# The copies that hold back the weight and constant loads in the depthwise-convolution channel loop

A Trainium2 kernel in Tile, reviewed for correctness before it was run.

## The reference

~~~python
import numpy as np
import jax
import jax.numpy as jnp
def _softmax(x, axis=-1):
    return jax.nn.softmax(x, axis=axis)
def _gelu(x):
    return jax.nn.gelu(x, approximate=True)
def _silu(x):
    return jax.nn.silu(x)
def _sigmoid(x):
    return jax.nn.sigmoid(x)
def _layernorm(x, axis=-1, eps=1e-5):
    m = jnp.mean(x, axis=axis, keepdims=True)
    v = jnp.var(x, axis=axis, keepdims=True)
    return (x - m) / jnp.sqrt(v + eps)
def _scatter_add(tgt, idx, src, axis=0):
    return tgt.at[idx].add(src)
def _segment_sum(src, seg, n):
    return jax.ops.segment_sum(src, seg, n)
kernel_name = 'mk_conv_seq_d2_conv_nchw384_93e2cc'
def setup_inputs(seed: int = 0):
    np.random.seed(seed)
    _w = jnp.asarray
    def _rec_inputs():
        import jax
        import jax.numpy as jnp
        _gk = jax.random.key(seed)
        x = 7.572e-06 + 1 * jax.random.normal(jax.random.fold_in(_gk, 1), (32, 384, 28, 28), jnp.float32)
        return x
    x = _rec_inputs()
    def _L0_conv_setup():
        import jax, jax.numpy as jnp
        import numpy as np
        C = 384
        H = 4 * C
        EPS_LN = 1e-06
        EPS_GRN = 1e-06
        key = jax.random.key(seed)
        ks = jax.random.split(key, 8)
        x = jax.random.normal(ks[0], (32, C, 28, 28), dtype=jnp.float32)
        dw_w = jax.random.normal(ks[1], (C, 1, 7, 7), dtype=jnp.float32) * 0.02
        dw_b = jnp.zeros((C,), dtype=jnp.float32)
        ln_g = jnp.ones((C,), dtype=jnp.float32)
        ln_b = jnp.zeros((C,), dtype=jnp.float32)
        w1 = jax.random.normal(ks[2], (C, H), dtype=jnp.float32) * 0.02
        b1 = jnp.zeros((H,), dtype=jnp.float32)
        grn_g = jnp.zeros((H,), dtype=jnp.float32)
        grn_b = jnp.zeros((H,), dtype=jnp.float32)
        w2 = jax.random.normal(ks[3], (H, C), dtype=jnp.float32) * 0.02
        b2 = jnp.zeros((C,), dtype=jnp.float32)
        return {'x': x, 'dw_w': dw_w, 'dw_b': dw_b, 'ln_g': ln_g, 'ln_b': ln_b, 'w1': w1, 'b1': b1, 'grn_g': grn_g, 'grn_b': grn_b, 'w2': w2, 'b2': b2}
    _L0_conv_all = _L0_conv_setup()
    _L0_conv_in = {k: v for k, v in _L0_conv_all.items() if k in ('dw_w', 'dw_b', 'ln_g', 'ln_b', 'w1', 'b1', 'grn_g', 'grn_b', 'w2', 'b2', )}
    del _L0_conv_all
    def _L1_conv_setup():
        import jax, jax.numpy as jnp
        import numpy as np
        B, C, H, W_SP = (32, 384, 64, 64)
        R = 8
        STD = 0.02
        key = jax.random.key(seed)
        ks = jax.random.split(key, 6)
        return {'x': jax.random.normal(ks[0], (B, C, H, W_SP), dtype=jnp.float32), 'W1': jax.random.normal(ks[1], (R, C), dtype=jnp.float32) * STD, 'W2_1': jax.random.normal(ks[2], (R, C // R), dtype=jnp.float32) * STD, 'W2_2': jax.random.normal(ks[3], (R,), dtype=jnp.float32) * STD, 'W3': jax.random.normal(ks[4], (R, C), dtype=jnp.float32) * STD, 'Wfc': jax.random.normal(ks[5], (C, 3 * R), dtype=jnp.float32) * STD}
    _L1_conv_all = _L1_conv_setup()
    _L1_conv_in = {k: v for k, v in _L1_conv_all.items() if k in ('W1', 'W2_1', 'W2_2', 'W3', 'Wfc', )}
    del _L1_conv_all
    return {
        "x": x,
        "L0_conv_dw_w": _L0_conv_in["dw_w"],
        "L0_conv_dw_b": _L0_conv_in["dw_b"],
        "L0_conv_ln_g": _L0_conv_in["ln_g"],
        "L0_conv_ln_b": _L0_conv_in["ln_b"],
        "L0_conv_w1": _L0_conv_in["w1"],
        "L0_conv_b1": _L0_conv_in["b1"],
        "L0_conv_grn_g": _L0_conv_in["grn_g"],
        "L0_conv_grn_b": _L0_conv_in["grn_b"],
        "L0_conv_w2": _L0_conv_in["w2"],
        "L0_conv_b2": _L0_conv_in["b2"],
        "L1_conv_W1": _L1_conv_in["W1"],
        "L1_conv_W2_1": _L1_conv_in["W2_1"],
        "L1_conv_W2_2": _L1_conv_in["W2_2"],
        "L1_conv_W3": _L1_conv_in["W3"],
        "L1_conv_Wfc": _L1_conv_in["Wfc"],
    }
def reference(x, L0_conv_dw_w, L0_conv_dw_b, L0_conv_ln_g, L0_conv_ln_b, L0_conv_w1, L0_conv_b1, L0_conv_grn_g, L0_conv_grn_b, L0_conv_w2, L0_conv_b2, L1_conv_W1, L1_conv_W2_1, L1_conv_W2_2, L1_conv_W3, L1_conv_Wfc):
    import jax
    import jax.numpy as jnp
    def _L0_conv_ref(x, dw_w, dw_b, ln_g, ln_b, w1, b1, grn_g, grn_b, w2, b2):
        import jax, jax.numpy as jnp
        import numpy as np
        C = 384
        H = 4 * C
        EPS_LN = 1e-06
        EPS_GRN = 1e-06
        residual = x
        y = jax.lax.conv_general_dilated(x, dw_w, window_strides=(1, 1), padding=[(3, 3), (3, 3)], dimension_numbers=('NCHW', 'OIHW', 'NCHW'), feature_group_count=C)
        y = y + dw_b[None, :, None, None]
        y = jnp.transpose(y, (0, 2, 3, 1))
        mu = jnp.mean(y, axis=-1, keepdims=True)
        var = jnp.mean(jnp.square(y - mu), axis=-1, keepdims=True)
        y = (y - mu) * jax.lax.rsqrt(var + EPS_LN) * ln_g + ln_b
        y = jnp.einsum('bhwc,cf->bhwf', y, w1) + b1
        y = jax.nn.gelu(y, approximate=False)
        gx = jnp.sqrt(jnp.sum(jnp.square(y), axis=(1, 2), keepdims=True))
        nx = gx / (jnp.mean(gx, axis=-1, keepdims=True) + EPS_GRN)
        y = grn_g * (y * nx) + grn_b + y
        y = jnp.einsum('bhwf,fc->bhwc', y, w2) + b2
        y = jnp.transpose(y, (0, 3, 1, 2))
        return residual + y
    def _L1_conv_ref(x, W1, W2_1, W2_2, W3, Wfc):
        import jax, jax.numpy as jnp
        import numpy as np
        B, C, H, W_SP = (32, 384, 64, 64)
        R = 8
        STD = 0.02
        b, c, h, w = x.shape
        r = W1.shape[0]
        avg = jnp.mean(x, axis=(2, 3))
        mx = jnp.max(x, axis=(2, 3))
        mn = jnp.min(x, axis=(2, 3))
        avg_out = avg @ W1.T
        max_out = jnp.einsum('brg,rg->br', mx.reshape(b, r, c // r), W2_1) * W2_2
        min_out = mn @ W3.T
        combined = jnp.concatenate([avg_out, max_out, min_out], axis=1)
        logits = combined @ Wfc.T
        return jax.nn.sigmoid(logits[:, :, None, None] + x)
    def _gn(v, G=32, eps=1e-5):
        B_, C_, H_, W_ = v.shape
        g = v.reshape(B_, G, C_ // G, H_, W_)
        m = jnp.mean(g, axis=(2, 3, 4), keepdims=True)
        s = jnp.var(g, axis=(2, 3, 4), keepdims=True)
        return ((g - m) / jnp.sqrt(s + eps)).reshape(v.shape)
    def _ln_c(v, eps=1e-6):
        m = jnp.mean(v, axis=1, keepdims=True)
        s = jnp.var(v, axis=1, keepdims=True)
        return (v - m) / jnp.sqrt(s + eps)
    def _ln_t(v, eps=1e-5):
        m = jnp.mean(v, axis=-1, keepdims=True)
        s = jnp.var(v, axis=-1, keepdims=True)
        return (v - m) / jnp.sqrt(s + eps)
    def _to_tokens(v):
        B_, C_, H_, W_ = v.shape
        return v.reshape(B_, C_, H_ * W_).transpose(0, 2, 1)
    def _from_tokens(t, like):
        B_, C_, H_, W_ = like.shape
        return t.transpose(0, 2, 1).reshape(B_, C_, H_, W_)
    x = _L0_conv_ref(x, L0_conv_dw_w, L0_conv_dw_b, L0_conv_ln_g, L0_conv_ln_b, L0_conv_w1, L0_conv_b1, L0_conv_grn_g, L0_conv_grn_b, L0_conv_w2, L0_conv_b2)
    x = _L1_conv_ref(x, L1_conv_W1, L1_conv_W2_1, L1_conv_W2_2, L1_conv_W3, L1_conv_Wfc)
    return x
~~~

## The kernel before

This version read memory that it had not written, or went out of bounds:

~~~text
RuntimeError: Attempt to read data for sbuf tensor yt_1_349 (id: 34) accessed memory that's uninitialized
~~~

Parts that the change does not touch are left out, as marked.

~~~python
from contextlib import ExitStack
import concourse.bass as bass
import concourse.tile as tile
from concourse import mybir
from concourse.masks import make_identity
from concourse._compat import with_exitstack
F32 = mybir.dt.float32
AF = mybir.ActivationFunctionType
ALU = mybir.AluOpType
AX = mybir.AxisListType
P = 128
C = 384
CB = C // P
FF = 4 * C
FB = FF // P
HW = 28
NT = HW * HW
NH = NT // 2
RH = HW // 2
R = 8
EPS = 1e-6
RW = 4
NJ = HW // RW
PW = P // RW
XC = 32
TC = 8
YC = 16
NB = P // XC
REACH = 3 * PW
MW = P + 2 * REACH
T0 = P - REACH
SN = 6 * PW + 7
S0 = T0 + REACH + P - 1 - 3 * PW - 3
FL = S0 + SN
YR = NJ * PW
SQ = 4
NQD = P // PW
FORMS = (
# ... lines 39 to 49 left out
UPSTEPS = (
# ... lines 51 to 66 left out
NS = len(UPSTEPS)
KT = FB // 3
SUMS = (
# ... lines 70 to 109 left out
STEPS = (
# ... lines 111 to 149 left out
SCALED = (1, 3, 2, 0)
ND = len(STEPS)
KD = FB // 4
NQ4 = NT // 4
SLOTS = 15
UD = 2
TURNED = 10
UG = 5
# ... lines 158 to 176 left out
):
    nc = tc.nc
    B = x.shape[0]
    N = NJ * B
    const = ctx.enter_context(tc.tile_pool(name="const", bufs=1))
    dram = ctx.enter_context(tc.tile_pool(name="dram", bufs=1, space=bass.MemoryType.DRAM))
    smp = ctx.enter_context(tc.tile_pool(name="smp", bufs=3))
    fs = [dram.tile([P + 1, FL], F32, name=f"fs_{cb}") for cb in range(CB)]
    NY = C // YC
    yd = dram.tile([P, C, YR], F32, name="yd")
    rsd = [dram.tile([P, YR], F32, name=f"rsd_{i}") for i in range(2)]
    u1d = dram.tile([KT, P, NS, P], F32, name="u1d")
    u2d = dram.tile([ND // UD, P, UD * KD * P], F32, name="u2d")
    ident = const.tile([P, P], F32, name="ident")
    make_identity(nc, ident)
    cv = const.tile([P, 5, CB], F32, name="cv")
    dwb_t, lng_t, lnb_t, b2_t, w21_t = (cv[:, i, :] for i in range(5))
    fv = const.tile([P, 3, FB], F32, name="fv")
    b1_t, gg_t, gb_t = (fv[:, i, :] for i in range(3))
    b1f = const.tile([P, FB], F32, name="b1f")
    ones_f = const.tile([P, P], F32, name="ones_f")
    nc.gpsimd.memset(ones_f, 1.0)
    NQ = 3 * CB
    gate = const.tile([P, NQ, R], F32, name="gate")
    fct = const.tile([P, CB, NQ, R], F32, name="fct")
    eps_t = const.tile([P, 1], F32, name="eps_t")
    nc.gpsimd.memset(eps_t, EPS)
    yip = ctx.enter_context(tc.tile_pool(name="yip", bufs=1))
    yis = {}
    ws = const.tile([P, CB * FF], F32, name="ws")
# ... lines 207 to 215 left out
    NA = len(FORMS) - 1
    room = const.tile([P, CB * NT + NA * NH], F32, name="room")
# ... lines 218 to 223 left out
    def load_y(b):
        yi = yis[b] = yip.tile([P, CB, NQD, YR], F32, tag="yi", name=f"yi_{b}")
        rb = rbs[b] = rbp.tile([P, NQD, YR], F32, tag="rb", name=f"rb_{b}")
# ... lines 227 to 245 left out
    def normed(b, cbs=range(CB)):
        if b not in accs:
            accs[b] = (
                xp.tile([P, CB, NT], F32, tag="x", name=f"acc_{b}") if b == 1 else room_acc
# ... lines 250 to 255 left out
    def affine(eng, out, in_, mul, add):
        if eng is nc.vector:
            eng.tensor_scalar(out, in_, mul, add, ALU.mult, ALU.add)
        else:
            eng.activation(out, in_, AF.Identity, bias=add, scale=mul)
    def forms_up(b, eng=nc.gpsimd):
        acc = accs.pop(b)
        o = feats[b] = {
# ... lines 264 to 283 left out
    with ExitStack() as one:
        tp = one.enter_context(tc.tile_pool(name="tp", bufs=1))
        xtp = one.enter_context(tc.tile_pool(name="xtp", bufs=2))
        ufp = one.enter_context(tc.tile_pool(name="ufp", bufs=3))
        ycp = one.enter_context(tc.tile_pool(name="ycp", bufs=2))
        psx = one.enter_context(tc.tile_pool(name="psx", bufs=3, space=bass.MemoryType.PSUM))
        psc = one.enter_context(tc.tile_pool(name="psc", bufs=4, space=bass.MemoryType.PSUM))
        sqp = one.enter_context(tc.tile_pool(name="sqp", bufs=2))
        scr = yip.tile([P, CB, NQD, YR], F32, tag="yi", name="scr")
        scr = scr.rearrange("p k q n -> p (k q n)")
        nscr = 0
        def scratch(shape, parts=P):
            nonlocal nscr
            n = 1
            for d in shape:
                n *= d
            t = scr[:parts, nscr : nscr + n]
            nscr += n
            if len(shape) == 1:
                return t
            names = "abc"[: len(shape)]
            return t.rearrange(
                f"p ({' '.join(names)}) -> p {' '.join(names)}", **dict(zip(names, shape))
            )
        dww = scratch([CB, 49])
        nc.sync.dma_start(dww, dw_w.rearrange("(cb p) t -> p cb t", p=P))
        tab = ws[:, : CB * FL].rearrange("p (cb m) -> p cb m", m=FL)
        dwb = tp.tile([P, C], F32, name="dwb")
# ... lines 312 to 317 left out
        tmat = [tp.tile([P, TC, FL], F32, name=f"tmat_{i}") for i in range(NT2)]
# ... lines 319 to 329 left out
        NK = C // TC
        def load_t(s, parts=1):
            base = fs[s * TC // P]
            n = TC // parts
            for i in range(parts):
                nc.sync.dma_start(
                    tmat[s % NT2][:, i * n : (i + 1) * n, :].rearrange("p c m -> p (c m)"),
                    bass.AP(
                        tensor=base.tensor,
                        offset=base.offset + (s * TC % P + i * n) * FL,
                        ap=[[1, P], [1, n * FL]],
                    ),
                )
        NPAD = 3
        xpad = [tp.tile([P, HW, PW], F32, name=f"xpad_{i}") for i in range(NPAD)]
        for t in xpad:
            nc.gpsimd.memset(t[:, :, HW:], 0.0)
        NX = C // XC
        NG = B // NB
        NXI = 8
        xi_last = tp.tile([P, NT], F32, name="xi_last")
        ssum = tp.tile([P, SQ, YR], F32, name="ssum")
        dws = tp.tile([P, 1], F32, name="dws")
        less = tp.tile([P, P], F32, name="less")
        nc.vector.memset(less, -1.0 / C)
        GT = NX * NG
# ... lines 356 to 369 left out
        def pad_x(i):
            dst = xpad[i % NPAD][:, :, :HW]
            src = xis.pop(i).rearrange("p (r w) -> p r w", w=HW)
            if i < NG:
                nc.gpsimd.tensor_copy(dst, src)
            else:
                nc.scalar.activation(dst, src, AF.Identity)
        keep = tc.keep_in_program_order
        def turn_x(i, h, xt, eng=nc.vector):
# ... lines 379 to 381 left out
            pt = psx.tile([P, 4, P], F32, tag="pt", name=f"pt_{i}_{h}")
            for j in range(j0, j1):
# ... lines 384 to 389 left out
                )
            dst = xv[:, j0:j1, :, g * NB : (g + 1) * NB]
            src = pt[:, : j1 - j0, :].rearrange("p j (c q) -> p j c q", q=NB)
            if eng is nc.vector:
                eng.tensor_copy(dst, src)
            else:
                eng.activation(dst, src, AF.Identity)
        def new_xt(k):
            return xtp.tile([P, XC, N], F32, tag="xt", name=f"xt_{k}")
# ... lines 399 to 403 left out
        SG = 20
        def gate_weights():
# ... lines 406 to 411 left out
            G = C // R
            nc.gpsimd.affine_select(
                out=grp_a, in_=grp, pattern=[[P, CB], [-G, R]], compare_op=ALU.is_ge,
                fill=0.0, base=0, channel_multiplier=1,
            )
            nc.gpsimd.affine_select(
                out=gate[:, CB : 2 * CB, :], in_=grp_a, pattern=[[-P, CB], [G, R]],
                compare_op=ALU.is_ge, fill=0.0, base=G - 1, channel_multiplier=-1,
            )
            pf = psx.tile([P, 4, P], F32, tag="pt", name="pf").rearrange("p a b -> p (a b)")
# ... lines 422 to 435 left out
        def form_w(name, wv, text, dst):
            t = ufp.tile([P, KT, P], F32, tag="uf", name=name)[:, : wv.shape[1], :]
            todo = sorted(terms(text), key=lambda x: -x[0])
            blks = [(sg, wv[:, :, int(k), m, :]) for sg, m, k in todo]
            if len(blks) > 1 and blks[0][0] > 0:
                (_, a), (sg, c) = blks[:2]
                nc.gpsimd.tensor_tensor(t, a, c, ALU.add if sg > 0 else ALU.subtract)
                del blks[:2]
            else:
                nc.gpsimd.tensor_scalar(t, blks[0][1], float(blks[0][0]), None, ALU.mult)
                del blks[:1]
            for sg, blk in blks:
                nc.gpsimd.tensor_tensor(t, t, blk, ALU.add if sg > 0 else ALU.subtract)
            stores.append((dst, t))
        def center_w(part):
            if part == 0:
                pb = psx.tile([P, 4, P], F32, tag="pt", name="pb").rearrange("p a b -> p (a b)")
                for f in range(FB):
                    for cb in range(CB):
                        nc.tensor.matmul(
                            pb[:, f : f + 1], w1r[:, cb, f * P : (f + 1) * P],
                            lnb_t[:, cb : cb + 1], start=(cb == 0), stop=(cb == CB - 1),
                        )
                nc.vector.tensor_tensor(b1f, pb[:, :FB], b1_t, ALU.add)
                for cb in range(CB):
                    nc.vector.tensor_scalar(
                        w1r[:, cb], w1r[:, cb], lng_t[:, cb : cb + 1], None, ALU.mult
                    )
                return
            f0 = (part - 1) * 4 * P
            pm = psx.tile([P, 4, P], F32, tag="pt", name=f"pm_{part}")
            pm = pm.rearrange("p a b -> p (a b)")
            for cb in range(CB):
                nc.tensor.matmul(
                    pm, less, w1r[:, cb, f0 : f0 + 4 * P], start=(cb == 0), stop=(cb == CB - 1)
                )
            for cb in range(CB):
                w = w1r[:, cb, f0 : f0 + 4 * P]
                nc.vector.tensor_tensor(w, w, pm, ALU.add)
        AHEAD = NG
        def pad_next(i):
            if i < GT:
                pad_x(i)
                if i + AHEAD < GT:
                    load_x(i + AHEAD)
        for i in range(AHEAD):
            load_x(i)
        xt = new_xt(0)
        for i in range(NG):
            pad_x(i)
            if i == 0:
                load_t(0, 2)
                nc.sync.dma_start(dwb, cvec[0:1, :].broadcast_to([P, C]))
            if i == NG - 2:
                for cb in range(CB):
                    if cb:
                        keep(sequences(cb))
                    keep(nc.scalar.dma_start(fs[cb][P:, :], zrow))
            if i == NG - 2:
                nc.gpsimd.tensor_copy(tmat[1][:, 0, :1], xpad[i % NPAD][:, 0, :1])
                load_t(1)
            if i + AHEAD < GT:
                load_x(i + AHEAD)
            for h in range(2):
                turn_x(i, h, xt, (nc.vector, nc.scalar)[h])
        pad_next(NG)
        later = {
            3: (
                ws.rearrange("p (cb f) -> p cb f", f=FF),
                w1.rearrange("(cb p) f -> p cb f", p=P),
            ),
            U2 - 3: (
                ws.rearrange("p (fb c) -> p fb c", c=C),
                w2.rearrange("(fb p) c -> p fb c", p=P),
            ),
            1: (fv, fvec.rearrange("v (fb p) -> p v fb", p=P)),
            2: (cv, cvec.rearrange("v (cb p) -> p v cb", p=P)),
            6: (awt[:, 0], aw[0].rearrange("(cb p) r -> p cb r", p=P)),
            7: (awt[:, 1], aw[1].rearrange("(cb p) r -> p cb r", p=P)),
            8: (w22b, w22.broadcast_to([P, R])),
            9: (wfc, wfcT),
        }
        SK = XC // TC
        PAIRS = TC // 2
        def conv(s, c2, yt, xt, b0, b1):
            t = tmat[s % NT2]
            nb = b1 - b0
            if not nb:
                return
            pc = psc.tile([P, 2, 256], F32, tag="pc", name=f"pc_{s}_{c2}_{b0}")
            for ci in range(2):
                c = 2 * c2 + ci
                if nb == B:
                    po = pc[:, ci, :N]
                    xc = xt[:, s % SK * TC + c, :]
                    after, before = xc[:, B:], xc[:, : N - B]
                    lo, hi = po[:REACH, : N - B], po[:, B:]
                else:
                    po = pc[:, ci, :N].rearrange("p (j b) -> p j b", b=B)[:, :, b0:b1]
                    xc = xt[:, s % SK * TC + c, :].rearrange("p (j b) -> p j b", b=B)[:, :, b0:b1]
                    after, before = xc[:, 1:], xc[:, : NJ - 1]
                    lo, hi = po[:REACH, : NJ - 1], po[:, 1:]
                keep(nc.tensor.matmul(po, t[:, c, P : 2 * P], xc, start=True, stop=False))
                keep(
                    nc.tensor.matmul(lo, t[:, c, 2 * P : T0 + MW], after, start=False, stop=False)
                )
                keep(nc.tensor.matmul(hi, t[:, c, :P], before, start=False, stop=True))
            cc = s * TC + 2 * c2
            cy = 2 * c2
            nc.vector.transpose(yt[:, cy : cy + 2, :], pc[:, :, :N])
            nonlocal sq
            if cy % SQ == 0:
                sq = sqp.tile([P, SQ, YR], F32, tag="sq", name=f"sq_{cc}_{b0}")
            for ci in range(2):
                nc.scalar.activation(
                    sq[:, cy % SQ + ci, :], yt[:, cy + ci, :], AF.Square,
                    bias=dwb[:, cc + ci : cc + ci + 1], scale=1.0,
                )
            if cy % SQ == SQ - 2:
                if cc < SQ:
                    nc.gpsimd.tensor_copy(ssum, sq)
                elif b1 < B:
                    nc.gpsimd.tensor_tensor(
                        late["s2"], ssum if s == NK - 2 and cy < SQ else late["s2"], sq, ALU.add
                    )
                else:
                    nc.gpsimd.tensor_tensor(ssum, ssum, sq, ALU.add)
        sq = None
        def sums_y(dst, yt, n0, n1):
            nc.vector.tensor_reduce(
                dst, yt[:, n0:n1, :].rearrange("p c n -> p n c"), AX.X, ALU.add
            )
        def new_yt(name):
            return ycp.tile([P, TC + 1, YR], F32, tag="yc", name=name)
        late = {}
        def late_tiles():
            t = new_xt(NX).rearrange("p c n -> p (c n)")
            n = 0
            for name, c in (
                ("yb0", TC + 1), ("yb1", TC + 1), ("s2", SQ), *((f"t{i}", 1) for i in range(10))
            ):
                late[name] = t[:, n * YR : (n + c) * YR].rearrange("p (c n) -> p c n", n=YR)
                n += c
        def finish(yt, part, s2, half):
            s1, s2r, mu, va = (late[f"t{1 + 5 * half + i}"][:, 0] for i in range(4))
            sums_y(s1, yt, TC - SQ, TC + 1)
            nc.vector.tensor_reduce(s2r, s2.rearrange("p c n -> p n c"), AX.X, ALU.add)
            nc.vector.scalar_tensor_tensor(mu, s1, dws, part, ALU.add, ALU.add)
            nc.vector.scalar_tensor_tensor(s1, mu, 1.0 / C**2, mu, ALU.mult, ALU.mult)
            nc.vector.scalar_tensor_tensor(va, s2r, 1.0 / C, s1, ALU.mult, ALU.subtract)
            nc.vector.tensor_scalar(va, va, 0.0, EPS, ALU.max, ALU.add)
            nc.scalar.activation(s2r, va, AF.Sqrt)
            rs = s1
            nc.vector.reciprocal(rs, s2r)
            nc.scalar.dma_start(rsd[half], rs)
            return rs
        STEPS_K = SK * PAIRS
        plan = [[] for _ in range(STEPS_K)]
        for n in range(2 * NG):
            plan[n * (STEPS_K - 2) // (2 * NG)].append(n)
        def spread(k, q, xn):
            for n in plan[q]:
                g, h = divmod(n, 2)
                i = k * NG + g
                if h == 0:
                    pad_next(i + 1)
                turn_x(i, h, xn)
        def first_image(n, yt):
            if n == 1:
                firsts["rs"] = finish(yt, firsts["part"], late["s2"], 0)
            elif n == 2 * PAIRS:
                rs = firsts["rs"]
                pr = [
                    psx.tile([P, 4, P], F32, tag="pt", name=f"pr_{i}").rearrange(
                        "p a b -> p (a b)"
                    )[:, : 2 * YR].rearrange("p (q n) -> p q n", n=YR)
                    for i in range(2)
                ]
                for q in range(NQD):
                    nc.tensor.matmul(
                        pr[q // 2][:, q % 2], ident[:, q * B : q * B + 1].to_broadcast([P, P]),
                        rs, start=True, stop=True,
                    )
                accs[0] = room_acc
                for cb in (1, 2, 0):
                    for i in range(2):
                        nc.vector.scalar_tensor_tensor(
                            room_acc[:, cb, i * NH : (i + 1) * NH].rearrange(
                                "p (r w) -> p r w", w=HW
                            ),
                            rows(yis[0][:, cb, 2 * i : 2 * i + 2]),
                            dwb_t[:, cb : cb + 1], rows(pr[i]), ALU.add, ALU.mult,
                        )
                forms_up(0, nc.vector)
        firsts = {}
        yt = new_yt("yt_0")
        nc.vector.memset(yt[:, TC, :], 0.0)
        for s in range(NK):
            k, si = divmod(s, SK)
            if s + 3 < NK:
                if s == 0:
                    for i in range(2, 4):
                        nc.gpsimd.tensor_copy(tmat[i][:, 0, :1], xpad[i % NPAD][:, 0, :1])
                        if i == 2:
                            load_t(i)
                load_t(s + 3)
            if s in later:
                dst, src = later[s]
                first = dst[:, :1] if len(dst.shape) == 2 else dst[:, 0, :1]
                nc.gpsimd.tensor_copy(first, yt[: dst.shape[0], 0, :1])
                nc.sync.dma_start(dst, src)
            if si == 0:
                xn = new_xt(k + 1) if k + 1 < NX else None
            if s == NK - 2:
                warm = smp.tile([P, 1], F32, tag="warm", name="warm", bufs=1)
                nc.scalar.activation(warm, eps_t, AF.Sqrt)
                late_tiles()
            if s == NK - 1:
                y2 = yt, new_yt("yt_a1")
                nc.vector.tensor_copy(late["yb0"][:, TC, :], yt[:, TC, :])
                for half, (b0, b1) in enumerate(((0, B0), (B0, B))):
                    if b0 == b1:
                        continue
                    if half:
                        y2 = late["yb0"], late["yb1"]
                        for i in range(0, NS, UG):
                            for t in range(2):
                                first_u1[t, i] = load_u1(t, i)
                    for n in range(2 * PAIRS):
                        i, c2 = divmod(n, PAIRS)
                        conv(NK - 2 + i, c2, y2[i], xt, b0, b1)
                        if c2 == PAIRS - 1:
                            for q in range(NQD):
                                (nc.sync, nc.scalar)[q % 2].dma_start(
                                    yd[
                                        q * B + b0 : q * B + b1,
                                        (NK - 2 + i) * TC : (NK - 1 + i) * TC, :,
                                    ],
                                    y2[i][q * B + b0 : q * B + b1, :TC, :],
                                )
                            if i == 0:
                                sums_y(y2[1][:, TC, :], y2[0], 0, TC + 1)
                        if i and c2 == PAIRS - 3:
                            part = late[f"t{5 * half}"][:, 0]
                            sums_y(part, y2[1], 0, TC - SQ)
                            if not half:
                                firsts["part"] = part
                        if half:
                            first_image(n, firsts["y"])
                    if not half:
                        firsts["y"] = y2[1]
                        load_y_part(0, yis[0], CB - 1, P - 2 * TC, P)
                first_image(2 * PAIRS, firsts["y"])
                if B0 < B:
                    finish(y2[1], part, ssum, 1)
            elif s < NK - 2:
                for c2 in range(PAIRS):
                    conv(s, c2, yt, xt, 0, B)
                    if k + 1 < NX:
                        spread(k + 1, si * PAIRS + c2, xn)
                nc.sync.dma_start(yd[:, s * TC : (s + 1) * TC, :], yt[:, :TC, :])
                yn = new_yt(f"yt_{s + 1}")
                sums_y(yn[:, TC, :], yt, 0, TC + 1)
                yt = yn
                if s == 35:
                    yi = yis[0] = yip.tile([P, CB, NQD, YR], F32, tag="yi", name="yi_0")
                    for cb in range(2):
                        load_y_part(0, yi, cb, 0, P)
                if s == NK - 3:
                    load_y_part(0, yis[0], CB - 1, 0, P - 2 * TC)
            if si == SK - 1:
                xt = xn
            if s == SG:
                gate_weights()
                nc.vector.tensor_reduce(dws, dwb, AX.X, ALU.add)
            if U1 - 2 <= s < U1:
                for part in ((0, 1), (2, 3))[s - U1 + 2]:
                    center_w(part)
            for dst, u in stores:
                nc.sync.dma_start(dst, u)
            stores.clear()
            i = s - U1
            if 0 <= i < NS:
                form_w(f"u1_{i}", w1v, UPSTEPS[i][1], u1d[:, :, i, :].rearrange("t p c -> p t c"))
            for i in range(ND):
                if s != U2 + i * (NK - 2 - U2) // ND:
                    continue
                form_w(
                    f"u2_{i}", w2v, STEPS[i][1],
                    u2d[i // UD].rearrange("p (u t c) -> p u t c", u=UD, c=P)[:, i % UD],
                )
    up2 = ctx.enter_context(tc.tile_pool(name="up2", bufs=1))
    NU2 = 5
    u2_tiles = [up2.tile([P, UD * KD * P], F32, name=f"u2_{i}") for i in range(NU2 - 1)]
    u2_tiles.append(ws[:, NU1 * UG * P :])
    rbp = ctx.enter_context(tc.tile_pool(name="rbp", bufs=1))
    tep = ctx.enter_context(tc.tile_pool(name="tep", bufs=2))
    junkp = ctx.enter_context(tc.tile_pool(name="junkp", bufs=1))
    yp = ctx.enter_context(tc.tile_pool(name="yp", bufs=2))
    xp = ctx.enter_context(tc.tile_pool(name="xp", bufs=2))
    dp = ctx.enter_context(tc.tile_pool(name="dp", bufs=1))
    d_room = dp.tile([P, SLOTS * KD * NQ4], F32, name="d_room")
    all_slots = [
        d_room[:, i * KD * NQ4 : (i + 1) * KD * NQ4].rearrange("p (t n) -> p t n", n=NQ4)
        for i in range(SLOTS)
    ]
    slots, reserved = list(all_slots), []
    psz = ctx.enter_context(tc.tile_pool(name="psz", bufs=8, space=bass.MemoryType.PSUM))
    def bank(name):
        return psz.tile([P, 512], F32, tag="pz", name=name)
    def load_x(b):
        xt = x_tiles[b] = xp.tile([P, CB, NT], F32, tag="x", name=f"x_{b}")
        nc.sync.dma_start(xt, x[b].rearrange("(cb p) n -> p cb n", p=P))
    def run(hooks, key):
        for fn in hooks.get(key, ()):
            fn()
    def gelu(b, f):
        y = ys[b][:, f, :]
        nc.scalar.activation(y, y, AF.Gelu, bias=b1f[:, f : f + 1], scale=1.0)
    def square(b, f):
        if f == 0:
            ssqs[b] = smp.tile([P, FB], F32, tag="ssq", name=f"ssq_{b}")
        junk = junkp.tile([P, NT], F32, tag="junk", name=f"junk_{b}_{f}")
        nc.scalar.activation(junk, ys[b][:, f, :], AF.Square, accum_out=ssqs[b][:, f : f + 1])
    def up(b, hooks):
        o = feats.pop(b)
        ym = ys[b] = yp.tile([P, FB, NT], F32, tag="y", name=f"y_{b}")
        wts, banks, zs = {}, {}, {}
        for t2 in range(0, KT, 2):
            for i, (opnd, _, bk, first, acts) in enumerate(UPSTEPS):
                for t in (t2, t2 + 1):
                    if i % UG == 0:
                        wts[t] = first_u1.pop((t, i), None) or load_u1(t, i)
                    if i == 0:
                        zs[t] = {
                            f"{m}{'ab'[h]}": ym[:, 3 * t + m, h * NH : (h + 1) * NH]
                            for m in range(3)
                            for h in range(2)
                        }
                        zs[t]["E"] = tep.tile([P, NH], F32, tag="te", name=f"te_{b}_{t}")
                    z = zs[t]
                    if (t, bk) not in banks:
                        banks[t, bk] = bank(f"ph_{b}_{t}_{bk}")
                    nc.tensor.matmul(
                        banks[t, bk][:, :NH], wts[t][:, i % UG, :], o[opnd],
                        start=(first == 1), stop=True, skip_group_check=True,
                    )
                    for src, how, to in acts:
                        p, d = banks[t, src][:, :NH], z[to]
                        if how == "copy":
                            nc.scalar.activation(d, p, AF.Identity)
                        elif how == "add":
                            nc.vector.tensor_tensor(d, d, p, ALU.add)
                        elif how == "sub":
                            nc.vector.tensor_tensor(d, d, p, ALU.subtract)
                        elif how == "rsub":
                            nc.vector.tensor_tensor(d, p, d, ALU.subtract)
                        elif how == "plus":
                            nc.vector.tensor_tensor(d, p, z["E"], ALU.add)
                        else:
                            nc.vector.tensor_tensor(d, p, z["E"], ALU.subtract)
                    run(hooks, (t2, 2 * i + t - t2))
    def grn(b):
        ssq = ssqs.pop(b)
        gx = smp.tile([P, FB], F32, tag="gx", name=f"gx_{b}")
        nc.scalar.activation(gx, ssq, AF.Sqrt)
        gs = smp.tile([P, 1], F32, tag="gs", name=f"gs_{b}")
        nc.vector.tensor_reduce(gs, gx, AX.X, ALU.add)
        pg = bank(f"pg_{b}")
        nc.tensor.matmul(pg[:, 0:1], ones_f, gs, start=True, stop=True)
        ge = smp.tile([P, 1], F32, tag="ge", name=f"ge_{b}")
        nc.vector.tensor_scalar(ge, pg[:, 0:1], 1.0 / FF, EPS, ALU.mult, ALU.add)
        gr = smp.tile([P, 1], F32, tag="gr", name=f"gr_{b}")
        nc.vector.reciprocal(gr, ge)
        gn = smp.tile([P, FB], F32, tag="gn", name=f"gn_{b}")
        nc.vector.scalar_tensor_tensor(gn, gx, gr, gg_t, ALU.mult, ALU.mult)
        gsc = gscs[b] = smp.tile([P, FB], F32, tag="gsc", name=f"gsc_{b}")
        nc.vector.tensor_scalar(gsc, gn, 1.0, None, ALU.add)
    def scale(b, f, eng=nc.scalar):
        y = ys[b][:, f, :]
        affine(eng, y, y, gscs[b][:, f : f + 1], gb_t[:, f : f + 1])
        scaled[b, f % 4] = scaled.get((b, f % 4), 0) + 1
    scaled, USES, last_spare = {}, {}, []
    for name in [x for d in SUMS for x in (d[1], d[3])] + [step[0] for step in STEPS]:
        USES[name] = USES.get(name, 0) + 1
    def sums(b):
        if b not in ops:
            yv = ys[b].rearrange("p (t k) n -> p t k n", k=4)
            o = {
                f"{k}{'abcd'[q]}": (yv[:, :, k, q * NQ4 : (q + 1) * NQ4], False)
                for k in range(4)
                for q in range(4)
            }
            spare = last_spare if b >= B - 2 else []
            if b >= max(1, B - 2):
                n = KD * NQ4
                if b == B - 2:
                    more = yip.tile([P, CB, NQD, YR], F32, tag="yi", name="more")
                    more = more.rearrange("p k q n -> p (k q n)")
                else:
                    more = room
                spare += [
                    more[:, i * n : (i + 1) * n].rearrange("p (t n) -> p t n", n=NQ4)
                    for i in range(more.shape[1] // n)
                ]
            ops[b] = o, dict(USES), spare, list(SUMS)
        o, uses, spare, todo = ops[b]
        while todo:
            name, a, sign, c = todo[0]
            if any(x[0] != "s" and scaled.get((b, int(x[0])), 0) < KD for x in (a, c)):
# ... lines 846 to 857 left out
            tc.keep_in_program_order(
                nc.gpsimd.tensor_tensor(
                    d[0], o[a][0], o[c][0], ALU.add if sign == "+" else ALU.subtract
                )
# ... lines 862 to 871 left out
    def down(b, hooks):
# ... lines 873 to 875 left out
        st = smp.tile([P, NQ], F32, tag="st", name=f"st_{b}")
        stq = smp.tile([P, 3, CB, 4], F32, tag="stq", name=f"stq_{b}")
# ... lines 878 to 884 left out
        for i, (opnd, _, bk, reads) in enumerate(STEPS):
            if i % UD == 0:
                wt = u2_tiles[(b * (ND // UD) + i // UD) % NU2]
                last_u2.append(nc.sync.dma_start(wt, u2d[i // UD]).ins)
                wt = wt.rearrange("p (u t c) -> p u t c", u=UD, c=P)
            first = bk not in banks
            if first:
                banks[bk] = bank(f"pz_{b}_{bk}")
            pz = banks[bk]
            for t in range(KD):
                nc.tensor.matmul(
                    pz[:, :NQ4],
                    wt[:, i % UD, t, :],
                    o[opnd][0][:, t, :],
                    start=(first and t == 0),
                    stop=(t == KD - 1),
                    skip_group_check=True,
# ... lines 902 to 935 left out
    def gate_store(b):
# ... lines 937 to 939 left out
        zt = smp.tile([P, NQ, R], F32, tag="zt", name=f"zt_{b}", bufs=1)
        nc.gpsimd.tensor_tensor(zt, gate, st.unsqueeze(2).to_broadcast([P, NQ, R]), ALU.mult)
        pa = bank(f"pa_{b}")
        nc.tensor.matmul(
            pa[:, :n], ones_f, zt.rearrange("p q r -> p (q r)"), start=True, stop=True
        )
        lt = smp.tile([P, CB, n], F32, tag="lt", name=f"lt_{b}", bufs=1)
# ... lines 947 to 950 left out
        lg = smp.tile([P, CB], F32, tag="lg", name=f"lg_{b}")
# ... lines 952 to 960 left out
    HF = FB // 2
    V, A = nc.vector, nc.scalar
# ... lines 963 to 1048 left out
def kernel(**inputs):
# ... lines 1050 to 1055 left out
    B = x.shape[0]
# ... lines 1057 to 1072 left out
    args = [
        nc.dram_tensor(k, v.shape, mybir.dt.from_np(v.dtype), kind="ExternalInput").ap()
        for k, v in arrays.items()
    ]
    args.append(nc.dram_tensor("out_0", (B, C, NT), F32, kind="ExternalOutput").ap())
# ... lines 1078 to 1082 left out
~~~

## The change

The first stage of the kernel runs the 7x7 depthwise convolution as matmuls, in 48 channel steps. Weights and per-channel vectors needed only later are loaded during those steps. Each such load is held back by a one-column GpSimd copy from the current `yt` tile into the load's destination, so the early x and Toeplitz loads get the DMA engines first. The change makes that copy take its column from the running-sum row of `yt` (row `TC`) instead of row 0.

~~~diff
--- before.py
+++ after.py
@@ -641,9 +641,9 @@
                 load_t(s + 3)
             if s in later:
                 dst, src = later[s]
                 first = dst[:, :1] if len(dst.shape) == 2 else dst[:, 0, :1]
-                nc.gpsimd.tensor_copy(first, yt[: dst.shape[0], 0, :1])
+                nc.gpsimd.tensor_copy(first, yt[: dst.shape[0], TC, :1])
                 nc.sync.dma_start(dst, src)
             if si == 0:
                 xn = new_xt(k + 1) if k + 1 < NX else None
             if s == NK - 2:
~~~

## The check

The check is the build for the chip, then a run in the instruction-level simulator with its race detector on. The run must end, and the outputs must be finite and agree with the reference within bounds. The ways it can end:

A. it passes
B. a data race: two accesses to the same memory (SBUF, PSUM or DRAM) that nothing orders, a PSUM bank conflict among them
C. a semaphore race: a wait that different increments can meet, or an increment or clear that is not ordered with a wait and can change what the wait sees
D. deadlock or hang: instructions wait on each other for ever, whether the build finds the cycle, the simulator stops, or the run times out
E. NaN or inf turns up in an output or on the way
F. wrong values: finite, but they differ from the reference by more than the check allows
G. a read of memory that was never written or still holds another tile's data, or an access out of bounds
H. the build refuses the kernel: no space, an operand or instruction that the hardware rules do not allow, or a check of the builder such as low-precision accumulation
I. the chip stops the program with an error

## The review, before the run

**The reported fault.** At the top of step `s`, `yt` is the tile made at the end of step `s - 1`. Its only write so far is `sums_y(yn[:, TC, :], yt, 0, TC + 1)`. Rows 0 to 7 are filled later, by the `nc.vector.transpose(yt[:, cy : cy + 2, :], ...)` of the same step. The old copy at `s = 1` therefore read an unwritten row of `yt_1`, which matches the message.

**The new read, over every trip.** The keys of `later` are 1, 2, 3, 6, 7, 8, 9 and `U2 - 3`.
- `yt_s` for 1 <= s <= 46 has row `TC` written on all 128 partitions and all 224 columns by the previous step's `sums_y`.
- `yt_0` has it from `nc.vector.memset(yt[:, TC, :], 0.0)`.
- `TC` = 8 is the last of the `TC + 1` rows, so the index is in bounds.
- `[: dst.shape[0], TC, :1]` gives [parts, 1], the shape of `first` for both 2-D and 3-D destinations. Shorter destinations read a prefix of written partitions.

**Ordering.** The copy has a RAW dependency on the Vector reduce. The load has a WAW dependency on the copy through `first`. Both are ordinary tile accesses, so Tile places the semaphores. Nothing rewrites row `TC` until the slot is recycled, and the recycle waits for this reader.

**Values.** The copied number lies inside `dst`, and the whole-destination DMA overwrites it. Nothing reads it in between, so numerics do not change.

**Deadlock.** The chain is convolution `s - 1`, its `sums_y`, the GpSimd copy, then the DMA on the sync queue. Convolution `s - 1` needs `load_t(s - 1)`, which was issued earlier, and an `xt` that already exists. Every edge points forward in program order. `ycp` has two slots, and `yt_s` already holds its slot through the row-`TC` write, so the copy asks for no new one.

**Reuse of `ws`.** At `s = 3` the load of `w1` follows the readers of `tab`. At `U2 - 3` the load of `w2` must follow the last `form_w` on `w1v`. `U1` and `U2` are not shown, but they are unchanged. The `u2` forms stop before `NK - 2`, so `load_u1` in the last step does not overtake them if it reuses `ws`.

**Other holding copies.** `tmat[1]`, `tmat[2]` and `tmat[3]` take column 0 of an `xpad` tile already filled by `pad_x`. These are safe.

**Space.** No tile changes size. PSUM in this stage is 3 + 4 banks. The earlier version built and reached simulation.

**Late tiles.** 9 + 9 + 4 + 10 = 32 rows exactly fill one `xt` slot, and `xt_10` is free by then. `t0` to `t9` do not overlap. `part`, `s2` and row `TC` are written before `finish` reads them.

**Least trusted place.** This is the split last step. With `nb < B`, the matmuls write only columns `b0:b1` of each group of 32 in `pc`. The transpose still reads `pc[:, :, :N]`, all 224 columns. The rest is what an earlier `pc` tile left in that bank.

The values are harmless if finite. Only partitions `q*B+b0 : q*B+b1` are stored to `yd`. The `rs` broadcast uses `ident[:, q * B : q * B + 1]`, so garbage partitions are multiplied by zero, and `max(va, 0) + EPS` keeps them finite. A strict ownership check on PSUM bytes could still refuse the read.

The old run stopped before this code, so its failure gives no evidence either way. The split is carried through stores, sums, `finish` and `first_image`, which looks like settled code rather than something new. The change does not touch it, and this remains the main doubt.

Chances: A 0.67, B 0.04, C 0.01, D 0.03, E 0.02, F 0.05, G 0.16, H 0.01, I 0.01.

Forecast: A.

## The result

The version read memory that it had not written, or went out of bounds.

~~~text
RuntimeError: Attempt to read data for psum tensor pc_46_0_0_3947 (id: 382) accessed memory that's potentially conflicting with
  - pc_45_0_0_3884 (line 525, id: 378)
~~~

## The repair

A later version passed the same check. Against the failing version:

~~~diff
--- before.py
+++ after.py
@@ -516,19 +516,23 @@
             9: (wfc, wfcT),
         }
         SK = XC // TC
         PAIRS = TC // 2
         def conv(s, c2, yt, xt, b0, b1):
             t = tmat[s % NT2]
             nb = b1 - b0
             if not nb:
                 return
-            pc = psc.tile([P, 2, 256], F32, tag="pc", name=f"pc_{s}_{c2}_{b0}")
+            if nb == B:
+                pc = psc.tile([P, 2, 256], F32, tag="pc", name=f"pc_{s}_{c2}_{b0}")
+            else:
+                pc = pcs.pop(0)
+                pcs.append(pc)
             for ci in range(2):
                 c = 2 * c2 + ci
                 if nb == B:
                     po = pc[:, ci, :N]
                     xc = xt[:, s % SK * TC + c, :]
                     after, before = xc[:, B:], xc[:, : N - B]
                     lo, hi = po[:REACH, : N - B], po[:, B:]
                 else:
                     po = pc[:, ci, :N].rearrange("p (j b) -> p j b", b=B)[:, :, b0:b1]
@@ -561,19 +565,19 @@
                 else:
                     nc.gpsimd.tensor_tensor(ssum, ssum, sq, ALU.add)
         sq = None
         def sums_y(dst, yt, n0, n1):
             nc.vector.tensor_reduce(
                 dst, yt[:, n0:n1, :].rearrange("p c n -> p n c"), AX.X, ALU.add
             )
         def new_yt(name):
             return ycp.tile([P, TC + 1, YR], F32, tag="yc", name=name)
-        late = {}
+        late, pcs = {}, []
         def late_tiles():
             t = new_xt(NX).rearrange("p c n -> p (c n)")
             n = 0
             for name, c in (
                 ("yb0", TC + 1), ("yb1", TC + 1), ("s2", SQ), *((f"t{i}", 1) for i in range(10))
             ):
                 late[name] = t[:, n * YR : (n + c) * YR].rearrange("p (c n) -> p c n", n=YR)
                 n += c
         def finish(yt, part, s2, half):
@@ -646,18 +650,24 @@
                 nc.sync.dma_start(dst, src)
             if si == 0:
                 xn = new_xt(k + 1) if k + 1 < NX else None
             if s == NK - 2:
                 warm = smp.tile([P, 1], F32, tag="warm", name="warm", bufs=1)
                 nc.scalar.activation(warm, eps_t, AF.Sqrt)
                 late_tiles()
             if s == NK - 1:
                 y2 = yt, new_yt("yt_a1")
+                for i in range(4):
+                    pcs.append(psc.tile([P, 2, 256], F32, tag="pc", name=f"pc_half_{i}"))
+                    for ci in range(2):
+                        nc.vector.memset(
+                            pcs[i][:, ci, :N].rearrange("p (j b) -> p j b", b=B)[:, :, B0:], 0.0
+                        )
                 nc.vector.tensor_copy(late["yb0"][:, TC, :], yt[:, TC, :])
                 for half, (b0, b1) in enumerate(((0, B0), (B0, B))):
                     if b0 == b1:
                         continue
                     if half:
                         y2 = late["yb0"], late["yb1"]
                         for i in range(0, NS, UG):
                             for t in range(2):
                                 first_u1[t, i] = load_u1(t, i)
~~~

## Which parts matter

Each of these was run through the same check:

- only the part of the repair at lines 570 to 570 (from `late = {}`) of the failing version: read memory that it had not written, or went out of bounds, as before
- the repair without its part at lines 525 to 525 (from `pc = psc.tile([P, 2, 256], F32, tag="pc", name=f"pc_{s}_{c2}_{b0}")`) of the failing version: read memory that it had not written, or went out of bounds, as before
- the repair without its part at lines 655 to 655 (from `nc.vector.tensor_copy(late["yb0"][:, TC, :], yt[:, TC, :])`) of the failing version: was refused by the build ("IndexError: pop from empty list /   line 1083, in kernel: convnext_gate_kernel(tc, *args) /   line 670, in convnext_gate_kernel: conv(NK - 2 + i, c2, y2[i], xt, b0, b1)")

## Why

**What the change settled.** The old stop was a read of an unwritten row of `yt_1`. The new run got past it and reached the last channel step, where an older, untouched fault stopped it.

**The fault.** `NK = C // TC` is 48. Steps 0 to 45 call `conv(s, c2, yt, xt, 0, B)`, and step 46 calls no `conv` at all. At `s == NK - 1` the loop first runs `conv(NK - 2 + i, c2, y2[i], xt, b0, b1)` with `(0, B0)`. Its first call, `n = 0`, has channel step 46, `c2 = 0` and `b0 = 0`. That is tile `pc_46_0_0`, the first one built with `nb < B`.

In that path each matmul output is cut by `[:, :, b0:b1]`. `N` is 7 × 32 = 224 columns per channel, and only columns `j * 32 + b` with `b < B0` are written. The remaining 7 × (32 − `B0`) columns of each channel are not. The value of `B0` is in a part left out, but the failure requires it to be below 32.

The one reader of `pc` is `nc.vector.transpose(yt[:, cy : cy + 2, :], pc[:, :, :N])`, which takes all 224 columns.

`psc` has `bufs=4`, and each full step makes four `pc` tiles. Counting `4 * s + c2`, `pc_45_0_0` is number 180 and `pc_46_0_0` is number 184, so the latter takes the former's slot. The unwritten columns still belong to `pc_45_0_0`, which is the tile the message names. The second half would read columns `0:B0` unwritten in the same way; the run did not get that far.

**The repair.** Three parts act together.
- Before the halves, four tiles `pc_half_0` to `pc_half_3` are made, and their columns `B0:` are set to 0.0 for both channels.
- `conv` with `nb < B` takes these tiles in rotation (`pcs.pop(0)`, then `pcs.append(pc)`) instead of a new tile.
- `late, pcs = {}, []` only creates the list.

In the first half the matmuls write `0:B0` and the memset has written the rest. In the second half the matmuls write `B0:B`, and `0:B0` holds the first half's results in the same tile. Every byte the transpose reads then has a write by its own tile. `start=True` overwrites only the columns the matmul addresses, so the zeros do not enter a sum.

**What the part runs decide.** The list alone still fails with the same kind of fault. Without the `conv` part the fault also remains, so the memsets do not help while `conv` makes its own tiles. Without the allocation the build stops with "pop from empty list". The allocation and the `conv` part are therefore both needed. Leaving out only the list line was not run; by the code the name would be missing.

**Cure or silence.** The unowned read is really removed. By the code shown, the values in those columns never reached `yd`, so the repair makes those lanes defined rather than correcting a number stored to `yd`.

**Not settled.** No run has the sharing of tiles without the memset. By the code the first use of each shared tile needs the memset (not run). The consumer of `rsd`, which is stored over all partitions, is left out.

## On a chip

Probably only the checker objects. The Trainium skill's PSUM page says bytes that a matmul does not write keep their old data and stay readable, so the transpose would move old convolution results into partitions that `yd[q * B + b0 : q * B + b1, ...]` does not store. The same lanes also go through `sq` and `finish` into `rsd`; the reader of `rsd` is left out, so whether it uses them cannot be seen.

## The review in hindsight

The review named the cause and chose another letter. It found the exact place ("the matmuls write only columns `b0:b1` of each group of 32 in `pc`. The transpose still reads `pc[:, :, :N]`") and even wrote "A strict ownership check on PSUM bytes could still refuse the read", yet gave G 0.16 and A 0.67.

The step that went wrong is "which looks like settled code rather than something new". It was assumed that this path had run cleanly before. The review had just said that the old run stopped earlier, so nothing shown supported the assumption.

It also weighed the doubt by value: "The values are harmless if finite." That answers for the output, not for a read of memory that still holds another tile's data, which the check counts as a failure of its own. The code decided it, given a `B0` above 0 and below `B` (its value is not shown): a fresh `psc.tile` in every `conv` call, four slots, four tiles per step, and only part of the columns written before a full read.

The finding that the new `yt` row is written on every trip was right, and the run got past that point.

## What to carry to other kernels

For each new tile from a rotating pool, compare the columns its own writers fill with the columns its reader takes. A partial write followed by a full read is a fault here, even when the extra lanes are thrown away. When a fix moves a run past its first stop, review the code after that stop as never run. To reuse a partly written tile, keep the same tile and write the remaining columns before its first full read, and still discard those lanes, since on later uses they hold stale values; setting up such tiles did nothing while `conv` still made its own.
